# A change to a kernel

A Trainium2 kernel in Tile for eight cores. Each change is traced through the code before it is run; then its result is given, and at the end why.

## The inputs

From the reference program:

~~~python
kernel_name = 'mk_seq_preln_d1_jaxref_r8_647397'
~~~

The reference program's inputs, by name, type and shape, before any split over the cores:

~~~text
L0_attn_x: bfloat16 [1, 2048, 128]
L0_attn_W_in: bfloat16 [2564, 128]
L0_attn_dw_weight: bfloat16 [256, 4]
L0_attn_dw_bias: bfloat16 [256]
L0_attn_W_out: bfloat16 [128, 256]
L0_attn_skip: bfloat16 [256]
L0_attn_dt_bias: bfloat16 [4]
L0_attn_theta_raw: bfloat16 [4, 128]
L0_attn_k_raw: bfloat16 [4, 128]
L0_ffn_router_w: bfloat16 [128, 8]
L0_ffn_router_b: bfloat16 [8]
L0_ffn_sw1: bfloat16 [128, 256]
L0_ffn_sb1: bfloat16 [256]
L0_ffn_sw2: bfloat16 [256, 128]
L0_ffn_sb2: bfloat16 [128]
L0_ffn_rw1: bfloat16 [8, 128, 256]
L0_ffn_rb1: bfloat16 [8, 256]
L0_ffn_rw2: bfloat16 [8, 256, 128]
L0_ffn_rb2: bfloat16 [8, 128]
~~~

## The kernel

This version passes the check below. Parts that the changes do not touch are left out, as marked.

~~~python
import numpy as np
import ml_dtypes
import concourse.bass as bass
from concourse import mybir
BF = mybir.dt.bfloat16
H = mybir.dt.float16
F32 = mybir.dt.float32
AF = mybir.ActivationFunctionType
OP = mybir.AluOpType
HB = 0.2
DT_MIN, DT_MAX = 0.0001, 0.1
K_MAX = 0.5
LN_EPS = 1e-5
L2_EPS = 1e-8
NT = 16
NC = 32
NG = 4
# ... lines 18 to 29 left out
    c2, half, tau = t // 64, (t // 32) % 2, t % 32
    blk = (c2[:, None] == c2[None, :]) & (half[:, None] == half[None, :])
    tri = np.where(half[None, :] == 0, t[:, None] >= t[None, :], t[:, None] <= t[None, :]) & blk
    selr = np.zeros((128, 32))
    selr[t, np.where(half == 1, tau, 31 - tau)] = 1
    selm = np.zeros((128, 2, 2))
    selm[t, half, c2] = 1
# ... lines 37 to 39 left out
    mk16 = (t[:, None] % 16 == np.arange(16)[None, :])
    selc = np.zeros((128, 12))
    selc[32, [0, 2, 5, 6, 8]] = [1, -1, 1, 1, -1]
    selc[0, [1, 3, 4, 7, 9]] = [1, -1, -1, 1, -1]
# ... lines 44 to 47 left out
def kernel(tc, ins, outs):
    nc = tc.nc
    V, S, P, T = nc.vector, nc.scalar, nc.gpsimd, nc.tensor
# ... lines 51 to 57 left out
    with tc.sbuf_pool(name="sb", bufs=1) as sb, \
            tc.sbuf_pool(name="wk", bufs=2) as wk, \
            tc.tile_pool(name="pmm", bufs=3, space=bass.MemoryType.PSUM) as pmm, \
            tc.tile_pool(name="pe_", bufs=2, space=bass.MemoryType.PSUM) as pe_, \
            tc.tile_pool(name="pz", bufs=2, space=bass.MemoryType.PSUM) as pz, \
            tc.tile_pool(name="po", bufs=1, space=bass.MemoryType.PSUM) as po:
        def mm_tile(shape, dt=F32, nm="mm"):
            return pmm.tile(shape, dt, tag="mm", name=nm)
        def sc_tile(shape, dt=F32, nm="sc"):
            return pe_.tile(shape, dt, tag="e", name=nm)
        def z_tile(shape, dt=F32, nm="z"):
            return pz.tile(shape, dt, tag="z", name=nm)
        def o_tile(shape, dt=F32, nm="o"):
            return po.tile(shape, dt, tag="o", name=nm)
        def tsc(eng, o, a, s1, op0=OP.mult, s2=None, op1=None):
            if s2 is None:
                eng.tensor_scalar(out=o, in0=a, scalar1=s1, scalar2=None, op0=op0)
            else:
                eng.tensor_scalar(out=o, in0=a, scalar1=s1, scalar2=s2, op0=op0, op1=op1)
        def tt(eng, o, a, b, op=OP.mult):
            eng.tensor_tensor(out=o, in0=a, in1=b, op=op)
        def stt(eng, o, a, s, b, op0=OP.mult, op1=OP.add):
            eng.scalar_tensor_tensor(out=o, in0=a, scalar=s, in1=b, op0=op0, op1=op1)
# ... lines 81 to 85 left out
        wdt = sb.tile([128, 1], BF, name="wdt")
# ... lines 87 to 90 left out
        idb = cb[:, :]
# ... lines 92 to 96 left out
        P.dma_start(out=tk[:, 0, :], in_=g["theta_raw"][0].partition_broadcast(128))
        P.dma_start(out=tk[:, 1, :], in_=g["k_raw"][0].partition_broadcast(128))
# ... lines 99 to 104 left out
        selr = cf[:, 0:32]
        selm = cf[:, 32:36].rearrange("p (a b) -> p a b", a=2)
        ee = cf[:, 36:100]
        mk16 = cf[:, 100:116]
        idf = cf[:, 116:244]
        selc = cf[:, 244:256]
        idh = ch[:, 0:128]
        cmask = ch[:, 128:256]
        trih = ch[:, 256:384]
        eeh = ch[:, 384:448]
        id64 = ch[0:64, 0:64]
# ... lines 116 to 118 left out
        wxn = sb.tile([64, 128], BF, name="wxn")
        P.dma_start(out=wxn[:], in_=W[bass.ds(256 + head * 64, 64), :])
        wbc = sb.tile([128, 4, 128], BF, name="wbc")
        P.dma_start(out=wbc[:], in_=W[bass.ds(516 + head * 512, 512), :].rearrange("(g n) d -> n g d", n=128))
        dww = sb.tile([64, 4], BF, name="dww")
        nc.sync.dma_start(out=dww[:], in_=g["dw_weight"][:, :])
        spid = nc.sync.partition_id()
        shead = spid // 2
        snh = spid % 2
        wn = sb.tile([64, 4, 128], BF, name="wn")
        for gi in range(4):
            nc.sync.dma_start(out=wn[:, gi, :], in_=W[bass.ds(516 + shead * 512 + snh * 64 + gi * 128, 64), :])
        dwb = sb.tile([1, 64], BF, name="dwb")
        nc.sync.dma_start(out=dwb[:], in_=g["dw_bias"][:].unsqueeze(0))
        skb = sb.tile([128, 64], BF, name="skb")
        nc.sync.dma_start(out=skb[:], in_=g["skip"][:].partition_broadcast(128))
        wzn = sb.tile([128, 2, 128], BF, name="wzn")
        nc.sync.dma_start(out=wzn[:], in_=W[0:256, :].rearrange("(k p) d -> p k d", p=128))
        won = sb.tile([128, 256], BF, name="won")
        nc.sync.dma_start(out=won[:], in_=g["W_out"][:, :])
        ones = sb.tile([128, 128], BF, name="ones")
        V.memset(ones[:], 1.0)
        ebase = sb.tile([128, 8], F32, name="ebase")
        V.memset(ebase[:], float(np.e))
        nhalf = sb.tile([128, 2], F32, name="nhalf")
        V.memset(nhalf[:], -0.5)
        XT = sb.tile([128, 4 + 2048], H, name="XT")
        V.memset(XT[:, 0:4], 0.0)
        E = sb.tile([64, 33, 33], F32, name="E")
        V.memset(E[:], 0.0)
        V.memset(E[:, :, 0:1], 1.0)
        FSf = [sb.tile([128, 8, 68], H, name=f"FSf{i}") for i in range(NG)]
        FSg = [sb.tile([128, 8, 68], H, name=f"FSg{i}") for i in range(NG)]
        for i in range(NG):
# ... lines 153 to 160 stand in the diff
        V.memset(FG[:, 1, 1:2], -HB)
        cc = sb.tile([128, 7], F32, name="cc")
        dt2 = sb.tile([128, 2, 4, NT], H, name="dt2")
        dsq = sb.tile([128, NT], F32, name="dsq")
        ek = sb.tile([128, 2, 64], F32, name="ek")
        akr = sb.tile([128, 64], F32, name="akr")
        akh = sb.tile([128, 64], H, name="akh")
        RR = sb.tile([128, NT, 64], H, name="RR")
        cps = z_tile([128, 8], F32, "cps")
        dps = z_tile([128, 16], F32, "dps")
        xr = sb.tile([128, 2048], BF, name="xr")
        def raw(q):
            tp = mm_tile([128, 4, 128], BF, "tr")
            for j in range(4):
                T.transpose(tp[:, j, :], xin[:, 4 * q + j, :], idb)
            S.copy(xr[:, 512 * q:512 * q + 512], tp[:].rearrange("p a b -> p (a b)"))
        def dtmm(q):
            for j in range(4):
                k = 4 * q + j
                T.matmul(dps[:, k:k + 1], xr[:, 128 * k:128 * k + 128], wdt[:], start=True, stop=True)
        st = sb.tile([128, NT, 6], F32, name="st")
        mean = sb.tile([128, NT], F32, name="mean")
        rstd = sb.tile([128, NT], F32, name="rstd")
        nmr = sb.tile([128, NT], F32, name="nmr")
        xn = sb.tile([128, NT, 128], H, name="xn")
        nsw = sb.tile([128, 2], F32, name="nsw")
        lna = sb.tile([128, NT], F32, name="lna")
        lnb = sb.tile([128, NT], F32, name="lnb")
        def lnstat(lo, hi):
            sl = slice(lo, hi)
            me, mo = st[:, sl, 1], st[:, sl, 4]
            ve, vo = st[:, sl, 2], st[:, sl, 5]
            tt(V, lna[:, sl], me, mo, OP.subtract)
            tt(V, lnb[:, sl], ve, vo, OP.add)
            stt(V, lna[:, sl], lna[:, sl], 0.25, lna[:, sl], OP.mult, OP.mult)
            tsc(V, lnb[:, sl], lnb[:, sl], 1.0 / 128, OP.mult, LN_EPS, OP.add)
            tt(V, mean[:, sl], me, mo, OP.add)
            tt(V, lnb[:, sl], lnb[:, sl], lna[:, sl], OP.add)
            tsc(V, mean[:, sl], mean[:, sl], 0.5)
            S.activation(lnb[:, sl], lnb[:, sl], AF.Ln)
            S.activation(rstd[:, sl], lnb[:, sl], AF.Exp, scale=-0.5)
        def xn_act(k):
            S.activation(xn[:, k, :], xin[:, k, :], AF.Identity, scale=rstd[:, k:k + 1], bias=nmr[:, k:k + 1])
        def xn_dve(k):
            tsc(V, xn[:, k, :], xin[:, k, :], mean[:, k:k + 1], OP.subtract, rstd[:, k:k + 1], OP.mult)
        def xt_T(q):
            tp = sc_tile([128, 4, 128], H, "tp")
            for j in range(4):
                T.transpose(tp[:, j, :], xn[:, 4 * q + j, :], idh)
# ... lines 210 to 247 stand in the diff
            m = 1
            while m <= 16:
                eng.tensor_copy(out=tS[:, :, 0], in_=FG[:, :, m])
                tsc(eng, tS[:, 0, 1:2], FG[:, 1, m:m + 1], cnA)
                tsc(eng, tS[:, 1, 1:2], FG[:, 1, m:m + 1], cnk, OP.mult, FG[:, 0, m:m + 1], OP.add)
                tt(eng, tP[:, :, :, 0:m], FG[:, :, 1:m + 1].unsqueeze(1).to_broadcast([128, 2, 2, m]),
# ... lines 254 to 274 stand in the diff
            ([(By, dnk), (Bv, dn1)], [(By, dA)]),
# ... lines 276 to 288 stand in the diff
        scu = sb.tile([128, NT], F32, name="scu")
# ... lines 290 to 295 stand in the diff
        sz = sb.tile([128, 2, 256], H, name="sz")
        b1T = sb.tile([128, 2, 9], F32, name="b1T")
        b1n = sb.tile([9, 256], BF, name="b1n")
        PP = sb.tile([64, 33, 33], H, name="PP")
# ... lines 300 to 357 stand in the diff
            q, i = pairs[x]
            yp = mm_tile([128, 512], F32, "yp")
            T.matmul(yp[:], GR[:, i, :], XT[:, 4 + 512 * q:516 + 512 * q], start=True, stop=True)
            yps[x] = yp
            if x in POOL_EN:
                yc = wk.tile([128, 512], H, name="yc")
                S.copy(yc[:], yp[:])
                yps[x] = yc
        def en_mul(x):
            q, i = pairs[x]
            en = wk.tile([128, 512], H, name="en", bufs=4)
            tt(P if x in POOL_EN else V, en[:], yps[x][:], XT[:, 4 + 512 * q:516 + 512 * q])
            ens[x] = en
        def en_mm(x):
            q, i = pairs[x]
            for j in range(4):
                k = 4 * q + j
                T.matmul(nps[:, i, k:k + 1], ens[x][:, 128 * j:128 * j + 128], ones[:, 0:1], start=True, stop=True, skip_group_check=True)
        def ld(q):
# ... lines 377 to 382 stand in the diff
            for k in ks:
                for h2 in range(2):
# ... lines 385 to 404 stand in the diff
            for k in range(8):
                tk0 = 4 + 128 * (8 * q + k)
# ... lines 407 to 526 stand in the diff
        def emm(lo, hi):
            n = hi - lo
            ept = sc_tile([33, 8, 64], H, "ept")
            for i in range(lo, hi):
                T.transpose(ept[:, i - lo, :], PP[:, i, :], id64)
            S.copy(PTs[:, :, 1, lo - 1:hi - 1], ept[:, 0:n, 32:64].rearrange("p s c -> p c s"))
            S.copy(PTs[:, :, 0, 33 - hi:33 - lo].rearrange("p c s -> p s c")[:, ::-1, :], ept[:, 0:n, 0:32])
# ... lines 534 to 548 stand in the diff
        w2 = sb.tile([128, 9, 2, 128], BF, name="w2")
        nc.sync.dma_start(out=w1[:, 0:8, :], in_=g["f_rw1"].rearrange("e d h -> d e h"))
        nc.sync.dma_start(out=w1[:, 8, :], in_=g["f_sw1"][:, :])
        for hh in range(2):
            nc.sync.dma_start(out=w2[:, 0:8, hh, :], in_=g["f_rw2"][:, hh * 128:hh * 128 + 128, :].rearrange("e h d -> h e d"))
            nc.sync.dma_start(out=w2[:, 8, hh, :], in_=g["f_sw2"][hh * 128:hh * 128 + 128, :])
        nc.sync.dma_start(out=b1n[0:8, :], in_=g["f_rb1"][:, :])
        nc.sync.dma_start(out=b1n[8:9, :], in_=g["f_sb1"][:].unsqueeze(0))
        b2 = sb.tile([8, 128], BF, name="b2")
        nc.sync.dma_start(out=b2[:], in_=g["f_rb2"][:, :])
        b2s = sb.tile([1, 128], BF, name="b2s")
        nc.sync.dma_start(out=b2s[:], in_=g["f_sb2"][:].unsqueeze(0))
        rw = sb.tile([128, 8], BF, name="rw")
# ... lines 562 to 571 stand in the diff
        f2, g2 = ef[:, 0, 0, 1:32], ef[:, 1, 0, 1:32]
        t_ = sb.tile([128, 10, 31], F32, name="t_")
# ... lines 574 to 672 stand in the diff
                    c = 8 * gi + 2 * j + c2
                    if c < NC - 1:
                        T.matmul(kp[64 * c2:64 * c2 + 64, j, :], KTf[:, 128 * j + 64 * c2:128 * j + 64 * c2 + 64], psi(c), start=True, stop=True, skip_group_check=True)
            if gi < NG - 1:
                S.activation(KN[:], kp[:], AF.Copy, scale=1.0 / 16)
# ... lines 678 to 739 stand in the diff
            (recv,) = ccx.sems
            inc = ccx.remote_dma_broadcast_einops(
                REC[:].rearrange("p r k c -> p r (k c)"), O[:].rearrange("p k c -> p (k c)"), remote_sem=recv,
                rearrange="R p (S m) -> S p R m")
# ... lines 744 to 746 left out
        yp = sc_tile([128, 2, 2, 128], H, "ytp")
        yT = sb.tile([128, 2, 256], H, name="yT")
        for k in range(2):
            tt(V, yz[:, k], REC[:, 0:8:2, k, :], REC[:, 1:8:2, k, :], OP.add)
            tt(V, yzf[:, k], yzf[:, k], sz[:, k])
            for i in range(2):
                T.transpose(yp[:, i, k, :], yzf[:, k, 128 * i:128 * i + 128], idh)
        V.tensor_copy(out=yT[:], in_=yp[:].rearrange("p i k t -> p i (k t)"))
        x1 = sb.tile([128, 2, 128], F32, name="x1")
# ... lines 756 to 775 left out
        V.tensor_copy(out=x2T[:], in_=x2p[:].rearrange("p a b -> p (a b)"))
# ... lines 777 to 791 left out
        V.tensor_copy(out=lg[:], in_=rp[:])
        top = sb.tile([128, 2, 8], F32, name="top")
        ex = sb.tile([128, 2, 8], F32, name="ex")
# ... lines 795 to 803 left out
        V.reduce_sum(out=sm[:], in_=ex[:], axis=mybir.AxisListType.X)
        V.reciprocal(out=sm[:], in_=sm[:])
# ... lines 806 to 808 left out
        V.tensor_copy(out=wtb[:], in_=wt[:])
# ... lines 810 to 814 left out
        V.tensor_copy(out=wtT[:], in_=wtp[:])
# ... lines 816 to 844 left out
~~~

## The check

Each version is built for the chip and then run in the instruction-level simulator with its race detector on. The run must end, and the outputs must be finite and agree with the reference within bounds. A version can fail by a data race, a semaphore race, a deadlock, NaN or inf, wrong values, a read of memory that it has not written, or a refusal by the build. The simulator fills memory that was never written with NaN and refuses most reads of bytes that still belong to an earlier tile. Tile gives a tile its slot at its first write; tiles of one tag take their slots in the order in which the code first writes them, while other ready work may be reordered; a deadlock over slots is found when the kernel is built.

## Change 1, to the kernel above

~~~diff
--- before.py
+++ after.py
@@ -153,8 +153,6 @@
             V.memset(FSf[i][:, :, 32:34], 1.0)
             V.memset(FSg[i][:, :, 32:34], 0.0)
         WT = sb.tile([128, 9, 128], H, name="WT")
-        V.memset(WT[:, 6, 0:64], 0.0)
-        V.memset(WT[:, 8, 64:128], 0.0)
         FG = sb.tile([128, 2, 33], F32, name="FG")
         V.memset(FG[:, 0, 0:2], 1.0)
         V.memset(FG[:, 1, 0:1], 0.0)
@@ -210,38 +208,88 @@
             return tp
         def xt_copy(q, tp):
             S.copy(XT[:, 4 + 512 * q:516 + 512 * q], tp[:].rearrange("p a b -> p (a b)"))
+        wnh = sb.tile([64, 4, 128], H, name="wnh")
+        By, Bv, Cy, Cv = (wnh[:, i, :] for i in range(4))
+        wxh = sb.tile([64, 128], H, name="wxh")
+        dwf = sb.tile([64, 4], F32, name="dwf")
+        DG = sb.tile([64, 10, 64], H, name="DG")
+        dwbh = sb.tile([1, 64], BF, name="dwbh")
+        skh = sb.tile([128, 64], F32, name="skh")
+        P.memset(DG[:, 9, :], 0.0)
+        P.tensor_copy(out=wxh[:], in_=wxn[:])
+        P.tensor_copy(out=dwf[:], in_=dww[:])
+        tt(P, DG[:, 5:9, :], id64.unsqueeze(1).to_broadcast([64, 4, 64]), dwf[:].unsqueeze(2).to_broadcast([64, 4, 64]))
         raw(0)
+        T.matmul(cps[:, 6:7], ones[:], wdt[:], start=True, stop=True, skip_group_check=True)
         raw(1)
         S.activation(ek[:], tk[:], AF.Exp, scale=-1.0)
         S.activation(ek[:], ek[:], AF.Ln, bias=1.0)
         for k in range(8):
             V.bn_stats(out=st[:, k, :], in_=xin[:, k, :])
         raw(2)
-        S.activation(ek[:], ek[:], AF.Exp, scale=-1.0)
-        for o in (0, 64):
-            S.activation(akr[o:o + 32, :], ek[o:o + 32, 1, :], AF.Copy, scale=K_MAX)
-            S.activation(akr[o + 32:o + 64, :], ek[o + 32:o + 64, 0, :], AF.Square, scale=float(np.pi))
-        P.tensor_copy(out=akh[:], in_=akr[:])
-        tt(P, akh[64:128, :], akr[64:128, :], akh[64:128, :], OP.subtract)
         for k in range(8, 12):
             V.bn_stats(out=st[:, k, :], in_=xin[:, k, :])
         raw(3)
-        lnstat(0, 8)
-        for q in range(4):
-            dtmm(q)
-        for i in range(2):
-            T.matmul(cps[64 * i:64 * i + 64, 0:6], akr[0:64, :], selc[0:64, 6 * i:6 * i + 6], start=True, stop=True, skip_group_check=True)
-        T.matmul(cps[:, 6:7], ones[:], wdt[:], start=True, stop=True, skip_group_check=True)
         for k in range(12, 16):
             V.bn_stats(out=st[:, k, :], in_=xin[:, k, :])
         S.copy(nsw[:, 1:2], dtb[:])
         S.activation(nsw[:, 0:1], cps[:, 6:7], AF.Copy, scale=-1.0)
-        lnstat(8, 16)
+        lnstat(0, 16)
+        for q in range(4):
+            dtmm(q)
+        S.activation(ek[:], ek[:], AF.Exp, scale=-1.0)
+        dt = sb.tile([128, NT], F32, name="dt")
+        GR = sb.tile([128, 2, 128], H, name="GR")
+        stt(V, dt[:], mean[:], nsw[:, 0:1], dps[:])
+        xn_dve(0)
+        tt(V, dt[:], dt[:], rstd[:])
+        xn_dve(1)
+        tsc(V, dt[:], dt[:], nsw[:, 1:2], OP.add, 20.0, OP.min)
+        S.activation(dt[:], dt[:], AF.Exp)
+        S.activation(dt[:], dt[:], AF.Ln, bias=1.0)
+        stt(V, nmr[:], mean[:], -1.0, rstd[:], OP.mult, OP.mult)
+        xn_dve(2)
+        xn_dve(3)
+        gp = sc_tile([128, 2, 128], F32, "gp")
+        for i in range(2):
+            for j in range(2):
+                T.matmul(gp[:, i, :], wbc[:, 2 * i + j, :], wbc[:, 2 * i + j, :], start=(j == 0), stop=(j == 1))
+        tp0 = xt_T(0)
+        tsc(V, dt[:], dt[:], DT_MIN, OP.max, DT_MAX, OP.min)
+        for o in (0, 64):
+            S.activation(akr[o:o + 32, :], ek[o:o + 32, 1, :], AF.Copy, scale=K_MAX)
+            S.activation(akr[o + 32:o + 64, :], ek[o + 32:o + 64, 0, :], AF.Square, scale=float(np.pi))
+        S.copy(GR[:], gp[:])
+        P.tensor_copy(out=akh[:], in_=akr[:])
+        tt(P, akh[64:128, :], akr[64:128, :], akh[64:128, :], OP.subtract)
+        tt(P, RR[:], akh[:].unsqueeze(1).to_broadcast([128, NT, 64]), mk16.unsqueeze(2).to_broadcast([128, NT, 64]))
+        dl = sb.tile([128, 2, NT, 2], F32, name="dl")
+        xn_dve(4)
+        for hf in range(2):
+            tt(V, dl[:, hf, :, :], dt[:].unsqueeze(2).to_broadcast([128, NT, 2]),
+               selm[:, hf, :].unsqueeze(1).to_broadcast([128, NT, 2]))
+        dcp = z_tile([64, 32], F32, "dcp")
+        T.matmul(dcp[:], dl[:].rearrange("p a b c -> p (a b c)"), selr, start=True, stop=True)
+        for i in range(2):
+            T.matmul(cps[64 * i:64 * i + 64, 0:6], akr[0:64, :], selc[0:64, 6 * i:6 * i + 6], start=True, stop=True, skip_group_check=True)
+        xt_copy(0, tp0)
         S.copy(cc[:, 0:6], cps[:, 0:6])
-        tt(P, RR[:], akh[:].unsqueeze(1).to_broadcast([128, NT, 64]), mk16.unsqueeze(2).to_broadcast([128, NT, 64]))
+        cA, ck, cnA, cnk, ccd, cco = (cc[:, i:i + 1] for i in range(6))
         tsc(P, cc[64:128, 5:6], cc[64:128, 5:6], 0.0, OP.mult, -1.0, OP.add)
-        stt(V, nmr[:], mean[:], -1.0, rstd[:], OP.mult, OP.mult)
-        cA, ck, cnA, cnk, ccd, cco = (cc[:, i:i + 1] for i in range(6))
+        rho = sb.tile([64, 32], F32, name="rho")
+        pf = sb.tile([64, 32], F32, name="pf")
+        om = sb.tile([64, 32], F32, name="om")
+        dth = sb.tile([128, NT], H, name="dth")
+        V.tensor_copy(out=dth[:], in_=dt[:])
+        tt(V, dsq[:], dt[:], dt[:])
+        V.tensor_copy(out=dt2[:, 0, 0, :], in_=dt[:])
+        xn_dve(5)
+        V.tensor_copy(out=dt2[:, 0, 2, :], in_=dsq[:])
+        tsc(V, om[:], dcp[:], -1.0 / HB, OP.mult, 1.0, OP.add)
+        xn_dve(6)
+        V.reciprocal(out=rho[:], in_=om[:])
+        V.tensor_tensor_scan(out=pf[:], data0=om[:], data1=om[:], initial=1.0, op0=OP.mult, op1=OP.bypass)
+        tsc(V, rho[:], rho[:], -1.0, OP.add)
         tS = sb.tile([128, 2, 2], F32, name="tS")
         tP = sb.tile([128, 2, 2, 16], F32, name="tP")
         def tables(eng):
@@ -254,21 +302,8 @@
                    tS[:].unsqueeze(3).to_broadcast([128, 2, 2, m]))
                 tt(eng, FG[:, :, m + 1:2 * m + 1], tP[:, :, 0, 0:m], tP[:, :, 1, 0:m], OP.add)
                 m *= 2
-        wnh = sb.tile([64, 4, 128], H, name="wnh")
-        By, Bv, Cy, Cv = (wnh[:, i, :] for i in range(4))
-        wxh = sb.tile([64, 128], H, name="wxh")
-        dwf = sb.tile([64, 4], F32, name="dwf")
-        DG = sb.tile([64, 9, 64], H, name="DG")
-        dwbh = sb.tile([1, 64], BF, name="dwbh")
-        skh = sb.tile([128, 64], F32, name="skh")
-        A64, nA64, nk64 = cc[0:64, 0:1], cc[0:64, 2:3], cc[0:64, 3:4]
-        P.tensor_copy(out=dwf[:], in_=dww[:])
-        P.tensor_copy(out=wnh[:], in_=wn[:])
-        P.tensor_copy(out=wxh[:], in_=wxn[:])
-        P.tensor_copy(out=dwbh[:], in_=dwb[:])
-        tsc(P, skh[:], skb[:], 0.5)
-        tsc(P, cc[:, 6:7], cc[:, 0:1], cnk)
         dA, dnA, dnk, dnkA, dn1 = (DG[:, i, :] for i in range(5))
+        dz = DG[:, 9, :]
         terms = [
             ([(By, id64)], [(Bv, id64)]),
             ([(Bv, id64)], [(By, dnA), (Bv, dnk)]),
@@ -276,13 +311,11 @@
             ([(Cy, id64)], [(Cv, id64)]),
             ([(Cv, dnA)], [(Cy, id64), (Cv, dnk)]),
             ([(Cy, dnk), (Cv, dA)], [(Cy, dn1)]),
-            ([], [(By, dA)]),
+            ([(By, dz)], [(By, dA)]),
             ([(By, dA)], [(By, dnkA)]),
-            ([(By, dnA)], []),
+            ([(By, dnA)], [(By, dz)]),
         ]
         WXT = sb.tile([128, 4, 64], H, name="WXT")
-        GR = sb.tile([128, 2, 128], H, name="GR")
-        dth = sb.tile([128, NT], H, name="dth")
         XDT = sb.tile([128, 2048], H, name="XDT")
         u = sb.tile([128, NT, 64], H, name="u")
         nrm = sb.tile([128, 2, NT], F32, name="nrm")
@@ -290,6 +323,7 @@
         sku = sb.tile([128, NT, 64], F32, name="sku")
         U = sb.tile([128, NT, 64], H, name="U")
         LD2 = sb.tile([128, NT, 64], H, name="LD2")
+        IVs = [sb.tile([128, 8, 2, 32], H, name=f"IV{i}") for i in range(NG)]
         WZT = sb.tile([128, 256], BF, name="WZT")
         WOT = sb.tile([128, 2, 128], BF, name="WOT")
         XTo = sb.tile([128, 256], H, name="XTo")
@@ -300,58 +334,8 @@
         PTs = sb.tile([33, NC, 2, 32], H, name="PTs")
         TTT = sb.tile([33, 2, 128], H, name="TTT")
         dtT = sb.tile([128, 128], H, name="dtT")
-        def gram():
-            gp = sc_tile([128, 2, 128], F32, "gp")
-            for i in range(2):
-                for j in range(2):
-                    T.matmul(gp[:, i, :], wbc[:, 2 * i + j, :], wbc[:, 2 * i + j, :], start=(j == 0), stop=(j == 1))
-            S.copy(GR[:], gp[:])
-        dt = sb.tile([128, NT], F32, name="dt")
-        stt(V, dt[:], mean[:], nsw[:, 0:1], dps[:])
-        xn_dve(0)
-        xn_dve(1)
-        tt(V, dt[:], dt[:], rstd[:])
-        gram()
-        xn_dve(2)
-        tsc(V, dt[:], dt[:], nsw[:, 1:2], OP.add, 20.0, OP.min)
-        S.activation(dt[:], dt[:], AF.Exp)
-        S.activation(dt[:], dt[:], AF.Ln, bias=1.0)
-        xn_dve(3)
-        tp0 = xt_T(0)
-        for k in range(12, 14):
-            xn_act(k)
-        xt_copy(0, tp0)
-        xn_dve(4)
-        tsc(V, dt[:], dt[:], DT_MIN, OP.max, DT_MAX, OP.min)
-        dl = sb.tile([128, 2, NT, 2], F32, name="dl")
-        xn_dve(5)
-        for hf in range(2):
-            tt(V, dl[:, hf, :, :], dt[:].unsqueeze(2).to_broadcast([128, NT, 2]),
-               selm[:, hf, :].unsqueeze(1).to_broadcast([128, NT, 2]))
-        dcp = z_tile([64, 32], F32, "dcp")
-        T.matmul(dcp[:], dl[:].rearrange("p a b c -> p (a b c)"), selr, start=True, stop=True)
-        rho = sb.tile([64, 32], F32, name="rho")
-        pf = sb.tile([64, 32], F32, name="pf")
-        om = sb.tile([64, 32], F32, name="om")
-        for k in range(14, 16):
-            xn_act(k)
-        V.tensor_copy(out=dth[:], in_=dt[:])
-        tt(V, dsq[:], dt[:], dt[:])
-        V.tensor_copy(out=dt2[:, 0, 0, :], in_=dt[:])
-        V.tensor_copy(out=dt2[:, 0, 2, :], in_=dsq[:])
-        xn_dve(6)
-        tsc(V, om[:], dcp[:], -1.0 / HB, OP.mult, 1.0, OP.add)
-        xn_dve(7)
-        V.reciprocal(out=rho[:], in_=om[:])
-        tp1 = xt_T(1)
-        xt_copy(1, tp1)
-        V.tensor_tensor_scan(out=pf[:], data0=om[:], data1=om[:], initial=1.0, op0=OP.mult, op1=OP.bypass)
-        tsc(V, rho[:], rho[:], -1.0, OP.add)
-        tt(V, dt2[:, 0, 1, :], dt[:], dt2[:, 0, 0, :], OP.subtract)
-        tt(V, dt2[:, 0, 3, :], dsq[:], dt2[:, 0, 2, :], OP.subtract)
-        tables(P)
         nps = o_tile([128, 2, NT], F32, "nps")
-        POOL_EN = (5,)
+        POOL_EN = (1, 3)
         ens, yps = {}, {}
         pairs = [(q, i) for q in range(4) for i in range(2)]
         def yp_mm(x):
@@ -377,6 +361,13 @@
             ldp = mm_tile([128, 4, 64], F32, "ldp")
             T.matmul(ldp[:], dtT[:], RR[:, 4 * q:4 * q + 4, :], start=True, stop=True)
             S.activation(LD2[:, 4 * q:4 * q + 4, :], ldp[:], AF.Ln, bias=1.0)
+        def iv(gi):
+            lp = mm_tile([128, 4, 128], F32, "lp")
+            for j in range(4):
+                k = 4 * gi + j
+                for a in range(2):
+                    T.matmul(lp[64 * a:64 * a + 64, j, :], LD2[:, k, :], trih, start=True, stop=True, skip_group_check=True)
+            S.activation(IVs[gi][:].rearrange("p c a t -> p (c a t)"), lp[:].rearrange("p a b -> p (a b)"), AF.Exp, scale=-1.0)
         def weights(k0):
             ks = list(range(k0, min(k0 + 4, 9)))
             wp = sc_tile([128, 4, 128], F32, "wp")
@@ -385,20 +376,17 @@
                     ts_ = terms[k][h2]
                     for n, (src, dg) in enumerate(ts_):
                         T.matmul(wp[:, k - k0, 64 * h2:64 * h2 + 64], src, dg, start=(n == 0), stop=(n == len(ts_) - 1), skip_group_check=True)
-            if k0 == 0:
-                S.copy(WT[:, 0:4, :], wp[:])
-            elif k0 == 4:
-                S.copy(WT[:, 4:6, :], wp[:, 0:2, :])
-                S.copy(WT[:, 6, 64:128], wp[:, 2, 64:128])
-                S.copy(WT[:, 7, :], wp[:, 3, :])
-            else:
-                S.copy(WT[:, 8, 0:64], wp[:, 0, 0:64])
-        def xdt(q):
+            S.copy(WT[:, k0:k0 + len(ks), :], wp[:, 0:len(ks), :])
+        def xdt(q, eng):
             bc = mm_tile([128, 4, 128], F32, "bc")
             for j in range(4):
                 k = 4 * q + j
                 T.matmul(bc[:, j, :], dth[:, k:k + 1].to_broadcast([128, 128]), idh, start=True, stop=True)
-            return lambda: tt(V, XDT[:, 512 * q:512 * q + 512], bc[:].rearrange("p a b -> p (a b)"), XT[:, 4 + 512 * q:516 + 512 * q])
+            src = bc
+            if eng is P:
+                src = wk.tile([128, 4, 128], H, name="bcs")
+                S.copy(src[:], bc[:])
+            return lambda: tt(eng, XDT[:, 512 * q:512 * q + 512], src[:].rearrange("p a b -> p (a b)"), XT[:, 4 + 512 * q:516 + 512 * q])
         def conv(q):
             up = mm_tile([128, 8, 64], F32, "up")
             T.matmul(up[:], ones[0:1, 0:128], dwbh[:].unsqueeze(1).to_broadcast([1, 8, 64]), start=True, stop=False, skip_group_check=True)
@@ -407,120 +395,147 @@
                 for j in range(4):
                     T.matmul(up[:, k, :], XT[:, tk0 - 3 + j:tk0 - 3 + j + 128], WXT[:, j, :], start=False, stop=(j == 3), skip_group_check=True)
             S.activation(u[:, 8 * q:8 * q + 8, :], up[:], AF.Silu)
+        def umul(q):
+            tt(P, U[:, 8 * q:8 * q + 8], u[:, 8 * q:8 * q + 8], scu[:, 8 * q:8 * q + 8].unsqueeze(2).to_broadcast([128, 8, 64]))
+        def skmul(q):
+            tt(P, sku[:, 8 * q:8 * q + 8], u[:, 8 * q:8 * q + 8], skh[:].unsqueeze(1).to_broadcast([128, 8, 64]))
+        def k_mm(gi):
+            t0 = 512 * gi
+            xs = XT[:, 4 + t0:516 + t0]
+            xds = XDT[:, t0:t0 + 512]
+            xs4 = xs.rearrange("p (c a t) -> p c a t", c=8, a=2)
+            xds4 = xds.rearrange("p (c a t) -> p c a t", c=8, a=2)
+            pa = mm_tile([128, 8, 2, 32], F32, "pa")
+            paf = pa[:].rearrange("p c a t -> p (c a t)")
+            pb = mm_tile([128, 8, 2, 32], F32, "pb")
+            T.matmul(paf, WT[:, 6, :], xds, start=True, stop=False)
+            T.matmul(paf, WT[:, 0, :], xs, start=False, stop=True)
+            T.matmul(pb[:, :, 0, :], WT[:, 8, :], xds4[:, :, 0, :], start=True, stop=False, skip_group_check=True)
+            T.matmul(pb[:, :, 1, :], WT[:, 7, :], xds4[:, :, 1, :], start=False, stop=False, skip_group_check=True)
+            T.matmul(pb[:, :, 0, :], WT[:, 2, :], xs4[:, :, 0, :], start=False, stop=False, skip_group_check=True)
+            T.matmul(pb[:, :, 1, :], WT[:, 1, :], xs4[:, :, 1, :], start=False, stop=True, skip_group_check=True)
+            return pa, pb
+        def q_mm(gi):
+            t0 = 512 * gi
+            xs = XT[:, 4 + t0:516 + t0]
+            xs4 = xs.rearrange("p (c a t) -> p c a t", c=8, a=2)
+            pa = mm_tile([128, 8, 2, 32], F32, "pa")
+            pb = mm_tile([128, 8, 2, 32], F32, "pb")
+            T.matmul(pa[:].rearrange("p c a t -> p (c a t)"), WT[:, 3, :], xs, start=True, stop=True)
+            T.matmul(pb[:, :, 0, :], WT[:, 4, :], xs4[:, :, 0, :], start=True, stop=False, skip_group_check=True)
+            T.matmul(pb[:, :, 1, :], WT[:, 5, :], xs4[:, :, 1, :], start=False, stop=True, skip_group_check=True)
+            return pa, pb
+        k0ab = []
         def fill():
-            tp3 = xt_T(3)
-            xt_copy(3, tp3)
+            xn_dve(7)
+            tp1 = xt_T(1)
+            xt_copy(1, tp1)
+            for k in range(12, 14):
+                xn_act(k)
             yp_mm(0)
+            xn_dve(8)
+            yield
             yp_mm(1)
-            xn_dve(8)
-            yield
+            en_mul(1)
             xn_dve(9)
             yield
+            for k in range(14, 16):
+                xn_act(k)
             xn_dve(10)
-            dtp = None
             yield
             xn_dve(11)
             tp2 = xt_T(2)
             xt_copy(2, tp2)
-            nc.sync.dma_start(out=XTo[:], in_=XT[:, bass.ds(4 + spid * 256, 256)])
             yp_mm(2)
             yield
             en_mul(0)
+            tt(V, dt2[:, 0, 1, :], dt[:], dt2[:, 0, 0, :], OP.subtract)
+            tt(V, dt2[:, 0, 3, :], dsq[:], dt2[:, 0, 2, :], OP.subtract)
             V.tensor_copy(out=dt2[:, 1], in_=dt2[:, 0])
             dtp = z_tile([128, 128], H, "dtp")
             T.transpose(dtp[:], dt2[:].rearrange("p a b k -> p (a b k)"), idh)
             S.copy(dtT[:], dtp[:])
-            yield
-            en_mul(1)
+            tp3 = xt_T(3)
+            xt_copy(3, tp3)
+            nc.sync.dma_start(out=XTo[:], in_=XT[:, bass.ds(4 + spid * 256, 256)])
             yp_mm(3)
+            en_mul(3)
+            tables(P)
+            yield
+            en_mul(2)
+            yp_mm(4)
             en_mm(0)
-            for j in range(4):
-                S.activation(DG[:, 5 + j, :], id64, AF.Copy, scale=dwf[:, j:j + 1])
-            yield
-            en_mul(2)
+            en_mm(1)
+            yield
+            en_mul(4)
+            yp_mm(5)
+            ld(0)
+            en_mm(2)
+            yield
+            en_mul(5)
             yp_mm(6)
-            en_mm(1)
-            yield
-            en_mul(3)
+            ld(1)
+            en_mm(4)
+            yield
+            en_mul(6)
             yp_mm(7)
-            en_mm(2)
-            yield
-            en_mul(6)
-            yp_mm(4)
             en_mm(3)
+            ld(2)
+            en_mm(5)
+            yield
+            en_mul(7)
+            x0 = xdt(0, V)
+            ld(3)
+            iv(0)
+            en_mm(6)
+            yield
+            x0()
+            iv(1)
+            en_mm(7)
+            iv(2)
+            yield
+            tsc(V, nrm[:], nps[:], 0.0, OP.max, L2_EPS, OP.add)
+            S.activation(nrm[:], nrm[:], AF.Ln)
+            S.activation(nrm[:], nrm[:], AF.Exp, scale=-0.5)
+            iv(3)
+            S.preload_act_table_set("silu_and_others")
             xp = sc_tile([128, 4, 64], F32, "xp")
             for j in range(4):
                 T.matmul(xp[:, j, :], wxh[:], DG[:, 5 + j, :], start=True, stop=True)
             S.copy(WXT[:], xp[:])
             yield
-            en_mul(7)
-            yp_mm(5)
-            en_mm(6)
-            yield
-            en_mul(4)
-            x0 = xdt(0)
-            en_mm(7)
-            for i, sc_ in ((0, A64), (1, nA64), (2, nk64), (3, cc[0:64, 6:7])):
-                S.activation(DG[:, i, :], id64, AF.Copy, scale=sc_)
-            S.activation(DG[:, 4, :], id64, AF.Copy, scale=-1.0)
-            yield
-            en_mul(5)
-            x1 = xdt(1)
-            en_mm(4)
-            yield
-            x0()
-            ld(0)
-            en_mm(5)
-            yield
-            x1()
-            x2 = xdt(2)
-            ld(1)
-            yield
-            tsc(V, nrm[:], nps[:], 0.0, OP.max, L2_EPS, OP.add)
-            S.activation(nrm[:], nrm[:], AF.Ln)
-            S.activation(nrm[:], nrm[:], AF.Exp, scale=-0.5)
-            x2()
-            x3 = xdt(3)
-            ld(2)
-            yield
-            ld(3)
-            x3()
-            S.preload_act_table_set("silu_and_others")
+            yield
+            weights(0)
+            yield
             yield
             conv(0)
             yield
-            zt = sc_tile([128, 4, 128], BF, "zt")
-            for i in range(2):
-                T.transpose(zt[:, i, :], wzn[:, i, :], idb)
-                T.transpose(zt[:, 2 + i, :], won[:, 128 * i:128 * i + 128], idb)
-            S.copy(WZT[:], zt[:, 0:2, :].rearrange("p a b -> p (a b)"))
-            S.copy(WOT[:], zt[:, 2:4, :])
+            weights(4)
+            weights(8)
             yield
             tt(V, scu[:], dt[:], nrm[:, 0, :])
             tsc(V, nrm[:, 1, :], nrm[:, 1, :], 16.0)
-            tt(P, U[:, 0:8], u[:, 0:8], scu[:, 0:8].unsqueeze(2).to_broadcast([128, 8, 64]))
-            yield
-            zps = mm_tile([128, 2, 256], F32, "zgp")
-            for k in range(2):
-                T.matmul(zps[:, k, :], XTo[:, 128 * k:128 * k + 128], WZT[:], start=True, stop=True)
-            S.activation(sz[:], zps[:], AF.Silu)
-            yield
-            conv(1)
-            S.preload_act_table_set("natural_log_exp_and_others")
-            yield
-            weights(0)
-            yield
-            weights(4)
-            weights(8)
+            umul(0)
+            yield
+            k0ab.append(k_mm(0))
             yield
             ttp = sc_tile([33, 2, 128], F32, "ttp")
             for j in range(2):
                 T.transpose(ttp[:, j, :], FG[:, j, :], idf)
             S.copy(TTT[:], ttp[:])
-            tt(P, U[:, 8:16], u[:, 8:16], scu[:, 8:16].unsqueeze(2).to_broadcast([128, 8, 64]))
-            yield
+            yield
+            xdt(1, P)()
+            yield
+        P.tensor_copy(out=wnh[:], in_=wn[:])
+        P.tensor_copy(out=dwbh[:], in_=dwb[:])
+        tsc(P, skh[:], skb[:], 0.5)
+        tt(P, DG[:, 0:1, :], id64.unsqueeze(1), cc[0:64, 0:1].unsqueeze(2).to_broadcast([64, 1, 64]))
+        tt(P, DG[:, 1:3, :], id64.unsqueeze(1).to_broadcast([64, 2, 64]), cc[0:64, 2:4].unsqueeze(2).to_broadcast([64, 2, 64]))
+        tsc(P, cc[:, 6:7], cc[:, 0:1], cnk)
+        tt(P, DG[:, 3:4, :], id64.unsqueeze(1), cc[0:64, 6:7].unsqueeze(2).to_broadcast([64, 1, 64]))
+        tsc(P, DG[:, 4, :], id64, -1.0)
         fl = fill()
-        batches = {8: (1, 9), 16: (9, 17), 24: (17, 25), 28: (25, 29), 32: (29, 33)}
+        batches = {8: (1, 9), 16: (9, 17), 24: (17, 25), 28: (25, 29)}
         def scale(lo, hi):
             n = hi - lo
             tt(V, PP[:, lo:hi, :], E[:, lo:hi, :], pf[:, lo - 1:hi - 1].unsqueeze(2).to_broadcast([64, n, 33]))
@@ -534,15 +549,23 @@
         for i in range(1, 33):
             stt(V, E[:, i, 1:i + 1], E[:, i - 1, 0:i], rho[:, i - 1:i], E[:, i - 1, 1:i + 1])
             next(fl, None)
-            if i in batches and i != 32:
+            if i in batches:
                 scale(*batches[i])
             if i in (10, 18, 26):
                 emm(i - 9, i - 1)
+            if i == 30:
+                emm(25, 29)
         for _ in fl:
             pass
         scale(29, 33)
-        emm(25, 33)
-        tt(P, sku[:], u[:], skh[:].unsqueeze(1).to_broadcast([128, NT, 64]))
+        EP = sb.tile([33, 64], H, name="EP")
+        epl = z_tile([33, 64], H, "epl")
+        T.transpose(epl[:], PP[:, 32, :], id64)
+        S.copy(EP[:], epl[:])
+        emm(29, 33)
+        ep = z_tile([128, 2, 2, 32], F32, "ep")
+        for fi in range(2):
+            T.matmul(ep[:, fi, :, :].rearrange("p a c -> p (a c)"), TTT[:, fi, :], EP[:], start=True, stop=True, skip_group_check=True)
         xown = sb.tile([128, 2, 128], BF, name="xown")
         nc.sync.dma_start(out=xown[:], in_=g["x"][0][bass.ds(spid * 256, 256), :].rearrange("(p two) d -> p two d", two=2))
         w1 = sb.tile([128, 9, 256], BF, name="w1")
@@ -562,10 +585,6 @@
         nc.sync.dma_start(out=rw[:], in_=g["f_router_w"][:, :])
         rb = sb.tile([1, 8], BF, name="rb")
         nc.sync.dma_start(out=rb[:], in_=g["f_router_b"][:].unsqueeze(0))
-        ep = sc_tile([128, 2, 2, 32], F32, "ep")
-        for fi in range(2):
-            T.matmul(ep[:, fi, 1, :], TTT[:, fi, :], PTs[:, :, 1, 31], start=True, stop=True)
-            T.matmul(ep[:, fi, 0, :], TTT[:, fi, :], PTs[:, :, 0, 0], start=True, stop=True)
         ef = sb.tile([128, 2, 2, 32], F32, name="ef")
         V.tensor_copy(out=ef[:], in_=ep[:])
         f1, g1 = ef[:, 0, 1, 0:31], ef[:, 1, 1, 0:31]
@@ -574,99 +593,64 @@
         Fp, Gp, m1, m2, m3, m4, de, rd, ro, rr = (t_[:, i, :] for i in range(10))
         SC = sb.tile([128, 31, 2], F32, name="SC")
         PSI = [sb.tile([128, 8, 2, 64], H, name=f"PSI{i}") for i in range(4)]
+        def mkpsi(i, a, eng):
+            n = 8 if i < 3 else 7
+            tt(eng, PSI[i][:, 0:n, a, :], eeh.unsqueeze(1).to_broadcast([128, n, 64]),
+               SC[:, 8 * i:8 * i + n, a].unsqueeze(2).to_broadcast([128, n, 64]))
         def trans():
             tt(V, m2, g1, g2)
             tt(V, m1, f1, f2)
             tt(V, m3, f1, g2)
             tt(V, m4, g1, f2)
-            yield
             stt(V, Fp, m2, cnA, m1)
             tt(V, m3, m3, m4, OP.add)
             stt(V, Gp, m2, cnk, m3)
-            yield
+            tt(V, m4, Fp, Fp)
             tsc(V, m1, Gp, cA)
-            tt(V, m2, Fp, Fp)
+            tsc(V, ro, Gp, cco)
             stt(V, m1, Fp, cnk, m1)
-            tsc(V, ro, Gp, cco)
-            yield
+            stt(V, rd, Gp, ccd, Fp)
             tt(V, m1, m1, Gp)
-            stt(V, rd, Gp, ccd, Fp)
-            tt(V, de, m1, m2, OP.add)
+            yield
+            tt(V, de, m1, m4, OP.add)
             V.reciprocal(out=rr, in_=de)
             yield
             for lo, a, b in ((0, rd, ro), (64, ro, rd)):
                 sl = slice(lo, lo + 64)
                 tt(V, SC[sl, :, 0], a[sl], rr[sl])
                 tt(V, SC[sl, :, 1], b[sl], rr[sl])
-            mkpsi(0, V)
-            yield
-        def mkpsi(i, eng):
-            n = 8 if i < 3 else 7
-            for a in range(2):
-                tt(eng, PSI[i][:, 0:n, a, :], eeh.unsqueeze(1).to_broadcast([128, n, 64]),
-                   SC[:, 8 * i:8 * i + n, a].unsqueeze(2).to_broadcast([128, n, 64]))
+            mkpsi(0, 1, P)
+            yield
+            mkpsi(0, 0, V)
+            yield
         O = sb.tile([128, NT, 64], H, name="O")
         KTs, QTs, KNs, STs = {}, {}, {}, {}
         def psi(c):
             return PSI[c // 8][:, c % 8, :, :].rearrange("p a b -> p (a b)")
-        def prod(gi):
-            t0 = 512 * gi
-            xs = XT[:, 4 + t0:516 + t0]
-            xds = XDT[:, t0:t0 + 512]
-            xs4 = xs.rearrange("p (c a t) -> p c a t", c=8, a=2)
-            xds4 = xds.rearrange("p (c a t) -> p c a t", c=8, a=2)
-            for fi, FS in ((0, FSf[gi]), (1, FSg[gi])):
-                fp = mm_tile([128, 8, 2, 32], F32, "fp")
-                T.matmul(fp[:].rearrange("p c a t -> p (c a t)"), TTT[:, fi, :],
-                         PTs[:, 8 * gi:8 * gi + 8, :, :].rearrange("p c a t -> p (c a t)"), start=True, stop=True)
-                S.copy(FS[:].rearrange("p c (a t) -> p c a t", a=2)[:, :, :, 0:32], fp[:])
-                yield
-            lp = mm_tile([128, 4, 128], F32, "lp")
-            for j in range(4):
-                k = 4 * gi + j
-                for a in range(2):
-                    T.matmul(lp[64 * a:64 * a + 64, j, :], LD2[:, k, :], trih, start=True, stop=True, skip_group_check=True)
-            IV = wk.tile([128, 8, 2, 32], H, name="IV")
-            S.activation(IV[:].rearrange("p c a t -> p (c a t)"), lp[:].rearrange("p a b -> p (a b)"), AF.Exp, scale=-1.0)
-            yield
-            def view(FS, off):
-                return FS[:, :, 0:66].rearrange("p c (a t) -> p c a t", a=2)[:, :, :, off:off + 32]
-            KT = wk.tile([128, 8, 2, 32], H, name="KT")
-            QT = wk.tile([128, 8, 2, 32], H, name="QT")
-            eng = V if gi == 0 else P
-            for which, dst, off in ((0, KT, 0), (1, QT, 1)):
-                pa = mm_tile([128, 8, 2, 32], F32, "pa")
-                paf = pa[:].rearrange("p c a t -> p (c a t)")
-                pb = mm_tile([128, 8, 2, 32], F32, "pb")
-                if which == 0:
-                    T.matmul(paf, WT[:, 6, :], xds, start=True, stop=False)
-                    T.matmul(paf, WT[:, 0, :], xs, start=False, stop=True)
-                    T.matmul(pb[:, :, 0, :], WT[:, 8, :], xds4[:, :, 0, :], start=True, stop=False, skip_group_check=True)
-                    T.matmul(pb[:, :, 1, :], WT[:, 7, :], xds4[:, :, 1, :], start=False, stop=False, skip_group_check=True)
-                    T.matmul(pb[:, :, 0, :], WT[:, 2, :], xs4[:, :, 0, :], start=False, stop=False, skip_group_check=True)
-                    T.matmul(pb[:, :, 1, :], WT[:, 1, :], xs4[:, :, 1, :], start=False, stop=True, skip_group_check=True)
-                else:
-                    T.matmul(paf, WT[:, 3, :], xs, start=True, stop=True)
-                    T.matmul(pb[:, :, 0, :], WT[:, 4, :], xs4[:, :, 0, :], start=True, stop=False, skip_group_check=True)
-                    T.matmul(pb[:, :, 1, :], WT[:, 5, :], xs4[:, :, 1, :], start=False, stop=True, skip_group_check=True)
-                p1 = wk.tile([128, 8, 2, 32], H, name="p1")
-                p2 = wk.tile([128, 8, 2, 32], H, name="p2")
-                tt(V, p1[:], pa[:], view(FSf[gi], off))
-                yield
-                tt(V, p2[:], pb[:], view(FSg[gi], off))
-                tt(eng, dst[:], p1[:], p2[:], OP.add)
-                if gi == 0:
-                    tt(V, dst[:, :, which, :], dst[:, :, which, :], IV[:, :, which, :])
-                yield
-            if gi > 0:
-                tt(V, KT[:, :, 0, :], KT[:, :, 0, :], IV[:, :, 0, :])
-                yield
-                tt(V, QT[:, :, 1, :], QT[:, :, 1, :], IV[:, :, 1, :])
-            if gi < NG - 1:
-                mkpsi(gi + 1, P)
-            KTf = KT[:].rearrange("p c a t -> p (c a t)")
-            QTf = QT[:].rearrange("p c a t -> p (c a t)")
-            kp = pe_.tile([128, 4, 128], F32, tag="e", name="kp")
+        def field(gi, fi, tile_fn):
+            fp = tile_fn([128, 8, 2, 32], F32, "fp")
+            T.matmul(fp[:].rearrange("p c a t -> p (c a t)"), TTT[:, fi, :],
+                     PTs[:, 8 * gi:8 * gi + 8, :, :].rearrange("p c a t -> p (c a t)"), start=True, stop=True)
+            S.copy((FSf, FSg)[fi][gi][:].rearrange("p c (a t) -> p c a t", a=2)[:, :, :, 0:32], fp[:])
+        def view(FS, off):
+            return FS[:, :, 0:66].rearrange("p c (a t) -> p c a t", a=2)[:, :, :, off:off + 32]
+        def prods(gi, which, pab, eng):
+            pa, pb = pab
+            dst = wk.tile([128, 8, 2, 32], H, name=("KT", "QT")[which], bufs=3)
+            p1 = wk.tile([128, 8, 2, 32], H, name="p1", bufs=3)
+            p2 = wk.tile([128, 8, 2, 32], H, name="p2", bufs=3)
+            tt(V, p1[:], pa[:], view(FSf[gi], which))
+            yield
+            tt(V, p2[:], pb[:], view(FSg[gi], which))
+            tt(eng, dst[:], p1[:], p2[:], OP.add)
+            (KTs, QTs)[which][gi] = dst
+            yield
+        def ivmul(gi, which):
+            dst = (KTs, QTs)[which][gi]
+            tt(V, dst[:, :, which, :], dst[:, :, which, :], IVs[gi][:, :, which, :])
+        def kn(gi):
+            KTf = KTs[gi][:].rearrange("p c a t -> p (c a t)")
+            kp = sc_tile([128, 4, 128], F32, "kp")
             KN = wk.tile([128, 4, 128], H, name="KN")
             for j in range(4):
                 for c2 in range(2):
@@ -678,62 +662,133 @@
             else:
                 S.activation(KN[:, 0:3], kp[:, 0:3], AF.Copy, scale=1.0 / 16)
                 S.activation(KN[0:64, 3], kp[0:64, 3], AF.Copy, scale=1.0 / 16)
-            yield
+            KNs[gi] = KN
+        def scores(gi):
+            KTf = KTs[gi][:].rearrange("p c a t -> p (c a t)")
+            QTf = QTs[gi][:].rearrange("p c a t -> p (c a t)")
             sp = sc_tile([128, 4, 128], F32, "sp")
             for j in range(4):
                 T.matmul(sp[:, j, :], KTf[:, 128 * j:128 * j + 128], QTf[:, 128 * j:128 * j + 128], start=True, stop=True)
             ST = wk.tile([128, 4, 128], H, name="ST")
             tt(V, ST[:], sp[:], cmask.unsqueeze(1).to_broadcast([128, 4, 128]))
-            QTs[gi], KNs[gi], STs[gi] = QTf, KN, ST
-            yield
+            STs[gi] = ST
         zb = {}
-        def chain(gi):
-            QTf, KN, ST = QTs[gi], KNs[gi], STs[gi]
-            for j in range(4):
-                k = 4 * gi + j
-                for c2 in range(2):
-                    c = 2 * k + c2
-                    if c == NC - 1:
-                        continue
-                    zp = z_tile([128, 64], F32, "zps")
-                    ps = slice(64 * c2, 64 * c2 + 64)
-                    T.matmul(zp[:], KN[ps, j, :], U[ps, k, :], start=True, stop=(c == 0))
-                    if c > 0:
-                        T.matmul(zp[:], psi(c), zb[c][:], start=False, stop=True)
-                    zn = wk.tile([128, 64], H, tag="zb", bufs=6, name="zb")
-                    if c2 == 0:
-                        V.tensor_copy(out=zn[:], in_=zp)
-                    else:
-                        S.copy(zn[:], zp[:])
-                    zb[c + 1] = zn
-                    yield
-                op_ = o_tile([128, 64], F32, "op_")
-                T.matmul(op_[:], ST[:, j, :], U[:, k, :], start=True, stop=False, skip_group_check=True)
-                for c2 in range(2):
-                    if 2 * k + c2 > 0:
-                        T.matmul(op_[64 * c2:64 * c2 + 64, :], QTf[:, 128 * j + 64 * c2:128 * j + 64 * c2 + 64], zb[2 * k + c2][:], start=False, stop=True, skip_group_check=True)
-                stt(V, O[:, k, :], op_[:], nrm[:, 1, k:k + 1], sku[:, k, :])
+        def zstep(c):
+            if c == NC - 1:
+                return
+            gi, k, c2 = c // 8, c // 2, c % 2
+            zp = z_tile([128, 64], F32, "zps")
+            ps = slice(64 * c2, 64 * c2 + 64)
+            T.matmul(zp[:], KNs[gi][ps, k % 4, :], U[ps, k, :], start=True, stop=(c == 0))
+            if c > 0:
+                T.matmul(zp[:], psi(c), zb[c][:], start=False, stop=True)
+            zn = wk.tile([128, 64], H, tag="zb", bufs=12, name="zb")
+            S.copy(zn[:], zp[:])
+            zb[c + 1] = zn
+        def ostep(k):
+            gi, j = k // 4, k % 4
+            QTf = QTs[gi][:].rearrange("p c a t -> p (c a t)")
+            op_ = o_tile([128, 64], F32, "op_")
+            T.matmul(op_[:], STs[gi][:, j, :], U[:, k, :], start=True, stop=False, skip_group_check=True)
+            for c2 in range(2):
+                if 2 * k + c2 > 0:
+                    T.matmul(op_[64 * c2:64 * c2 + 64, :], QTf[:, 128 * j + 64 * c2:128 * j + 64 * c2 + 64], zb[2 * k + c2][:], start=False, stop=True, skip_group_check=True)
+            stt(V, O[:, k, :], op_[:], nrm[:, 1, k:k + 1], sku[:, k, :])
+        field(0, 0, mm_tile)
+        field(0, 1, sc_tile)
+        tr = trans()
+        next(tr)
+        pk = prods(0, 0, k0ab[0], V)
+        next(pk)
+        next(tr)
+        next(pk)
+        next(tr)
+        ivmul(0, 0)
+        next(tr)
+        skmul(0)
+        kn(0)
+        q0 = q_mm(0)
+        pq = prods(0, 1, q0, V)
+        next(pq)
+        next(pq)
+        ivmul(0, 1)
+        def extras():
+            zt = mm_tile([128, 4, 128], BF, "zt")
+            for i in range(2):
+                T.transpose(zt[:, i, :], wzn[:, i, :], idb)
+                T.transpose(zt[:, 2 + i, :], won[:, 128 * i:128 * i + 128], idb)
+            S.copy(WZT[:], zt[:, 0:2, :].rearrange("p a b -> p (a b)"))
+            S.copy(WOT[:], zt[:, 2:4, :])
+            yield
+            conv(1)
+            umul(1)
+            yield
+            zps = mm_tile([128, 2, 256], F32, "zgp")
+            for k in range(2):
+                T.matmul(zps[:, k, :], XTo[:, 128 * k:128 * k + 128], WZT[:], start=True, stop=True)
+            S.activation(sz[:], zps[:], AF.Silu)
+            yield
+            bp = mm_tile([128, 2, 10], BF, "bp")
+            for i in range(2):
+                T.transpose(bp[:, i, 0:9], b1n[:, 128 * i:128 * i + 128], idb[0:9, 0:9])
+            S.copy(b1T[:], bp[:, :, 0:9])
+            S.preload_act_table_set("gelu_and_others")
+            yield
+        def groupA(gi):
+            field(gi, 0, mm_tile)
+            yield
+            field(gi, 1, mm_tile)
+            yield
+            pab = k_mm(gi)
+            pr = prods(gi, 0, pab, P)
+            next(pr)
+            yield
+            next(pr)
+            yield
+            pab = q_mm(gi)
+            pr = prods(gi, 1, pab, P)
+            next(pr)
+            yield
+            next(pr)
+            ivmul(gi, 0)
+            yield
+            mkpsi(gi, 0, P)
+            mkpsi(gi, 1, P)
+            ivmul(gi, 1)
+            yield
+        def groupB(gi):
+            kn(gi)
+            yield
+            scores(gi)
+            yield
+        def work():
+            scores(0)
+            yield
+            yield from groupA(1)
+            ex = extras()
+            yield from ex
+            x2 = xdt(2, P)
+            x2()
+            yield
+            yield from groupB(1)
+            x3 = xdt(3, P)
+            x3()
+            yield
+            skmul(1)
+            for gi in range(2, NG):
+                yield from groupA(gi)
                 yield
-        def weave(*gens):
-            gens = list(gens)
-            while gens:
-                for x in list(gens):
-                    try:
-                        next(x)
-                    except StopIteration:
-                        gens.remove(x)
-        p0 = prod(0)
-        next(p0)
-        tr = trans()
-        weave(tr, p0)
-        for gi in range(1, NG):
-            weave(chain(gi - 1), prod(gi))
-        weave(chain(NG - 1))
-        bp = sc_tile([128, 2, 10], BF, "bp")
-        for i in range(2):
-            T.transpose(bp[:, i, 0:9], b1n[:, 128 * i:128 * i + 128], idb[0:9, 0:9])
-        S.copy(b1T[:], bp[:, :, 0:9])
-        S.preload_act_table_set("gelu_and_others")
+                yield from groupB(gi)
+        wkr = work()
+        for k in range(NT):
+            zstep(2 * k)
+            next(wkr, None)
+            zstep(2 * k + 1)
+            next(wkr, None)
+            while (k + 1) % 4 == 0 and k + 1 < NT and (k + 1) // 4 not in STs:
+                next(wkr)
+            ostep(k)
+            next(wkr, None)
         ms.__exit__(None, None, None)
         REC = sb.tile([128, 8, 2, 64], H, name="REC")
         with tc.collective(replica_groups=groups, shared_outs=[REC[:]], sems=1) as ccx:
~~~

### Trace

1. The hunks, in order.
 - Setup: the two `WT` memsets go.
 - Prologue: reordered. `DG` grows to 10 slices with a Pool-built zero slice 9, and `dcp` is now written before `cps[...,0:6]`.
 - Terms: the empty lists become `(By, dz)`. `IVs` (4 persistent tiles) replace the rotating `IV`.
 - `POOL_EN` becomes (1, 3). `xdt` takes an engine and a `bcs` staging tile.
 - New helpers: `iv`, `umul`, `skmul`, `k_mm`, `q_mm`. `fill` is rewritten and `k0ab` holds two "mm" tiles.
 - Batches: 32 is dropped. `EP`, `epl` and `ep` move to the "z" pool.
 - `trans` and `mkpsi` are changed, and `prods`, `kn`, `scores`, `zstep` and `ostep` replace `prod`, `chain` and `weave`. KT, QT, p1 and p2 get bufs=3, and zb gets 12.

2. `WT`. Does any half stay unwritten? `terms[6]` is `([(By, dz)], [(By, dA)])` and `terms[8]` is `([(By, dnA)], [(By, dz)])`, so all 18 halves have one start and one stop. `S.copy(WT[:, k0:k0 + len(ks), :], wp[:, 0:len(ks), :])` copies 4, 4 and 1 rows. `dz` is `DG[:,9,:]`, zeroed by `P.memset(DG[:, 9, :], 0.0)`. `By` is `wnh`, written on Pool ahead of `fl = fill()`. The removed zeros are replaced by products with zero.

3. `DG` slices. Old scales for 0 to 4 were cc0, cc2, cc3, cc6 and -1. The new lines give `DG[:,0:1]` from `cc[0:64,0:1]`, `DG[:,1:3]` from `cc[0:64,2:4]`, `DG[:,3:4]` from `cc[0:64,6:7]` after `tsc(P, cc[:, 6:7], ...)`, and `DG[:,4]` from -1. Slices 5 to 8 come from `dwf`, copied one line earlier. Each broadcast has matching shape, for example [64,1,1] to [64,1,64], and all operands are in SBUF, which Pool needs because it cannot touch PSUM.

4. "z" pool, two slots. First writes go `cps` (column 6), `dps`, `dcp`, `dtp`, `epl`, `ep`, `zps`. Does `dcp` need `cps` to die first, while `cps[...,0:6]` is written later? `dps` has its last read in `stt(V, dt[:], mean[:], nsw[:, 0:1], dps[:])`, which precedes `dl` and hence `dcp`, so a slot is free. `dtp` can take the slot of `cps` (last read `S.copy(cc[:, 0:6], ...)`) or `dcp` (last read `om`). `epl` and `ep` fit after that. No cycle.
 In `cps`, the second group has start=True on quadrants already holding column 6. The Trainium skill's PSUM page says `first_mm` clears bits and not data; column 6 is read into `nsw` earlier and never accumulated again.

5. Prologue data. `akr` is filled for partitions 0:32, 32:64, 64:96 and 96:128 before `akh` and before the `cps` matmul. `lnstat(0, 16)` follows `bn_stats` for 0 to 15. `xt_T(0)` follows `xn_dve(0..3)`. `xt_T(1)` uses 4, 5 and 6 from the prologue and 7 from the first line of `fill`. `xt_T(2)` uses 8 to 11, and `xt_T(3)` uses `xn_act(12..15)`, whose `nmr` is already set. `dt2[:,0,0]` and `dt2[:,0,2]` are copied before the two residual subtracts in `fill`, which precede the copy to `dt2[:,1]`. Nothing is unwritten.

6. `en` slots, 4. The write order is 1, 0, 3, 2, 4, 5, 6, 7. After `en_mul(2)` the live set is {1,0,3,2}; `en_mm(0)` and `en_mm(1)` leave {3,2}; 4 enters and 2 goes; 5 gives {3,4,5} and 4 goes; 6 gives {3,5,6} and 3 and 5 go; 7 gives {6,7}. It never exceeds four. For x in (1, 3) Pool reads `yc` in SBUF. Chunks of `XT` are ready: pair 2 follows `xt_copy(1)`, pair 4 follows `xt_copy(2)`, pair 6 follows `xt_copy(3)`. All eight `en_mm` precede `nrm`.

7. "mm" slots, 3. Could the early `k_mm(0)` starve later users? It holds `pa` and `pb`. After it `fill` takes one `bc`, freed by `S.copy(src[:], bc[:])`; `field(0, 0, mm_tile)` takes the same third slot and is freed by its copy; `field(0, 1, sc_tile)` uses the other pool. `pk` then reads both. `q_mm(0)` comes only after both reads. Earlier, `x0`'s `bc`, the `ldp` of `ld(3)` and the `lp` of `iv(0)` make three, the latter two freed on ScalarE. Closed without a cycle.

8. Logs and inverses. `iv(gi)` reads `LD2` rows 4gi to 4gi+3; `iv(0..3)` stand after `ld(0..3)`, and `dtT` precedes `ld(0)`. `ivmul` touches half 0 of KT and half 1 of QT, as the removed lines did. Exp and Ln stand before the silu preload in code.

9. Batches and boundary. `emm` covers (1,9), (9,17), (17,25), (25,29) and (29,33); the fourth at i=30 follows `scale` at 28. `PTs[...,0,33-hi:33-lo]` gets 4:8 then 0:4, so the array is full before `field`. For `ep`: the old `PTs[:,:,1,31]` is row 32, columns 32:64, and `PTs[:,:,0,0]` is row 32, columns 0:32. `EP` is the transpose of `PP[:, 32, :]`, and "(a c)" puts columns 0:32 at a=0. The values match.

10. `trans`. `tt(V, m4, Fp, Fp)` overwrites m4 after `tt(V, m3, m3, m4, OP.add)` consumed it, and `de` uses m1+m4. Four `next(tr)` calls reach four yields, so both halves of `PSI[0]` exist before `kn(0)`, which reads `psi`.

11. The work generator, yields numbered. scores(0) is 1; groupA(1) 2 to 8; extras 9 to 12; x2 13; kn(1) 14; scores(1) 15; x3 16; groupA(2) 17 to 23; bare yield 24; kn(2) 25; scores(2) 26; groupA(3) 27 to 33; 34; kn(3) 35; scores(3) 36. Each k consumes three.
 - k=0: scores(0) is traced before `ostep(0)`.
 - k=3: steps 10 and 11, then the `while` pulls 12 to 15, so KNs[1] exists before `zstep(8)`.
 - k=6 ends with kn(2); k=7 begins with scores(2), ahead of `zstep(16)`.
 - k=10 ends kn(3) and scores(3) early enough for `zstep(24)`.
 `umul(1)` is at step 10 and `skmul(1)` at 17, before `ostep(8)` (after step 30). `XDT` chunk 1 is made in `fill`, chunk 2 at 13 before step 19, and chunk 3 at 16 before 29.

12. Rotation in "wk". KN and ST have 2: kn(2) comes after zsteps 0 to 7, scores(2) after osteps 0 to 3; kn(3) at step 35 after zstep(20), past zstep(15). The fourth KT and QT come at steps 29 and 31, after osteps 0 to 3. zb has 12, read within a few steps. Do KT and QT share a tag through the variable `dst`? `FSf` tiles in a list comprehension under bufs=1 stay live together under distinct names, so the name makes the tag.

13. Tail. `zstep(31)` returns; `KN[64:128,3]` of group 3 is unwritten but also unread, since c=30 uses `ps` 0:64. `bp` reads `b1n`, whose DMAs precede. Growth in SBUF is about 10 KiB with the total not formable, as `xin` and others are left out. The printed tiles are far from 208 KiB.

14. Weighing. No fault was met. The riskiest new access is the pair `pa`, `pb` held in `k0ab` across the end of the recurrence with only one "mm" slot left; `field(0, 1, sc_tile)` and the single `bc` close it. Second is `dcp` ahead of `cps`, closed by the early last read of `dps`. The forecast is that the version passes, with residual doubt for lines left out.

Verdict before the run: it passes the check (chance of passing: 86 in 100).

### Result

The version passed the check.

## Why change 1 passed

A near version produced NaN or inf:

~~~text
concourse.bass_interp.WorkerFailure: Worker process crashed during simulation: 1 (exit code 1), 2 (exit code 1), 3 (exit code 1), 4 (exit code 1), 5 (exit code 1), 6 (exit code 1), 7 (exit code 1), 8 (exit code 1)
Worker 1 raised bass_rust.NonfiniteError: tp_376 has 16384 nan elements, 25%
(The other workers' errors are in this exception's `raised`, and on stderr.)
~~~

From that version to this one:

~~~diff
--- before.py
+++ after.py
@@ -428,4 +428,5 @@
         k0ab = []
         def fill():
+            xn_dve(7)
             tp1 = xt_T(1)
             xt_copy(1, tp1)
@@ -437,5 +438,4 @@
             yp_mm(1)
             en_mul(1)
-            tsc(P, cc[:, 6:7], cc[:, 0:1], cnk)
             xn_dve(9)
             yield
@@ -532,4 +532,7 @@
         tt(P, DG[:, 0:1, :], id64.unsqueeze(1), cc[0:64, 0:1].unsqueeze(2).to_broadcast([64, 1, 64]))
         tt(P, DG[:, 1:3, :], id64.unsqueeze(1).to_broadcast([64, 2, 64]), cc[0:64, 2:4].unsqueeze(2).to_broadcast([64, 2, 64]))
+        tsc(P, cc[:, 6:7], cc[:, 0:1], cnk)
+        tt(P, DG[:, 3:4, :], id64.unsqueeze(1), cc[0:64, 6:7].unsqueeze(2).to_broadcast([64, 1, 64]))
+        tsc(P, DG[:, 4, :], id64, -1.0)
         fl = fill()
         batches = {8: (1, 9), 16: (9, 17), 24: (17, 25), 28: (25, 29)}
@@ -547,6 +550,4 @@
             stt(V, E[:, i, 1:i + 1], E[:, i - 1, 0:i], rho[:, i - 1:i], E[:, i - 1, 1:i + 1])
             next(fl, None)
-            if i == 1:
-                xn_dve(7)
             if i in batches:
                 scale(*batches[i])
~~~

The place most easily broken is `xt_T(1)`. It transposes `xn[:, 4]` to `xn[:, 7]` into one `tp` tile.

The prologue writes only slices 0 to 6 (`xn_dve(0)` to `xn_dve(6)`). The removed code ran `xn_dve(7)` before `tp1 = xt_T(1)`. In this version `xn_dve(7)` is the first line of `fill()`, directly above `tp1 = xt_T(1)`, so slice 7 is traced as written before its read.

In the near version that line stood in the loop under `if i == 1:`, after `next(fl, None)`. The first `next` already runs `xt_T(1)`, so the transpose read a slice that no instruction had yet written. Tile derives its dependencies from the order in which the code traces accesses, so a later write cannot feed an earlier read.

The message fits: `tp` is [128, 4, 128], 65536 elements, and one slice is 128 × 128 = 16384, the reported count and 25%. It names `tp_376` without naming `xt_T(1)`, but in the printed code only `xt_T` names a tile `tp`, and of its four calls only `xt_T(1)` lacked a slice in the near version.

The diff also adds the writes of `DG[:, 3:4, :]` and `DG[:, 4, :]`, which the near version had nowhere, although `weights(0)` and `weights(4)` read these slices through `dn1` and `dnkA`. That is a second unwritten read, later in the code, which this message does not report.

The deciding rule comes from the check's statement that unwritten memory holds NaN, and from the code's order.

On a chip. No chip run of this version is shown, and a pass in the simulator leaves that open.

The trace in hindsight. The forecast was right. Step 5 decided it: "7 from the first line of `fill`" is exactly the line the near version lacked there. Step 3 checked the writes of `DG` slices 3 and 4, which the near version also lacked. A false statement, without effect on the verdict: step 1 puts `EP` in the "z" pool, but the code takes it from `sb`, and only `epl` and `ep` are "z" tiles.

Step 12 closes its tag question on a guess, "so the name makes the tag", and step 13 rests on left-out allocations. The run settles both far enough: the build found neither a slot deadlock nor a lack of space. It also settles the `k0ab` doubt of step 14, which ranked that slot question above the write of slice 7.

Recounted and holding: 18 halves of `WT`, four yields in `trans`, 36 yields in `work`, the `en` peak of four, and about 9 KiB of growth against the stated 10.

To carry over. When straight-line code is moved into a generator advanced from a loop, list the slices each transpose reads and check that every one is written earlier in traced order, counting what runs inside the first `next` before the loop body's later lines.
